# A change to a kernel

A Trainium2 kernel in raw Bass. Each change is traced through the code before it is run; then its result is given, and at the end why.

## The reference

~~~python
import numpy as np
import jax
import jax.numpy as jnp
def _softmax(x, axis=-1):
    return jax.nn.softmax(x, axis=axis)
def _gelu(x):
    return jax.nn.gelu(x, approximate=True)
def _silu(x):
    return jax.nn.silu(x)
def _sigmoid(x):
    return jax.nn.sigmoid(x)
def _layernorm(x, axis=-1, eps=1e-05):
    m = jnp.mean(x, axis=axis, keepdims=True)
    v = jnp.var(x, axis=axis, keepdims=True)
    return (x - m) / jnp.sqrt(v + eps)
def _scatter_add(tgt, idx, src, axis=0):
    return tgt.at[idx].add(src)
def _segment_sum(src, seg, n):
    return jax.ops.segment_sum(src, seg, n)
kernel_name = 'mk_macaron_d1_jaxref_r4_c71fda'
def setup_inputs(seed: int=0):
    np.random.seed(seed)
    _w = jnp.asarray
    def _L0_attn_setup():
        import jax, jax.numpy as jnp
        import numpy as np
        D_MODEL = 256
        key = jax.random.key(seed)
        kx, kq, kk, kv, ko = jax.random.split(key, 5)
        s = 1.0 / np.sqrt(D_MODEL)
        return {'x': jax.random.normal(kx, (4, 1024, D_MODEL), dtype=jnp.float32), 'W_q': jax.random.normal(kq, (D_MODEL, D_MODEL), dtype=jnp.float32) * s, 'W_k': jax.random.normal(kk, (D_MODEL, D_MODEL), dtype=jnp.float32) * s, 'W_v': jax.random.normal(kv, (D_MODEL, D_MODEL), dtype=jnp.float32) * s, 'W_o': jax.random.normal(ko, (D_MODEL, D_MODEL), dtype=jnp.float32) * s}
    _L0_attn_in = _L0_attn_setup()
    def _L0_ffn_setup():
        import jax, jax.numpy as jnp
        import numpy as np
        B, S, H, FF, E = (4, 1024, 256, 1024, 8)
        EPS = 1e-05
        key = jax.random.key(seed)
        ks = jax.random.split(key, 8)
        std = 0.02
        return {'x': jax.random.normal(ks[0], (B, S, H), jnp.float32), 'norm_weight': jnp.ones((H,), jnp.float32), 'router_w': jax.random.normal(ks[1], (E, H), jnp.float32) * std, 'router_b': jnp.zeros((E,), jnp.float32), 'fc1_w': jax.random.normal(ks[2], (E, FF, H), jnp.float32) * std, 'fc1_b': jnp.zeros((E, FF), jnp.float32), 'fc2_w': jax.random.normal(ks[3], (E, H, FF), jnp.float32) * std, 'fc2_b': jnp.zeros((E, H), jnp.float32)}
    _L0_ffn_in = _L0_ffn_setup()
    _d = {'L0_attn_x': _L0_attn_in['x'], 'L0_attn_W_q': _L0_attn_in['W_q'], 'L0_attn_W_k': _L0_attn_in['W_k'], 'L0_attn_W_v': _L0_attn_in['W_v'], 'L0_attn_W_o': _L0_attn_in['W_o'], 'L0_ffn_norm_weight': _L0_ffn_in['norm_weight'], 'L0_ffn_router_w': _L0_ffn_in['router_w'], 'L0_ffn_router_b': _L0_ffn_in['router_b'], 'L0_ffn_fc1_w': _L0_ffn_in['fc1_w'], 'L0_ffn_fc1_b': _L0_ffn_in['fc1_b'], 'L0_ffn_fc2_w': _L0_ffn_in['fc2_w'], 'L0_ffn_fc2_b': _L0_ffn_in['fc2_b']}
    _x0 = _d['L0_attn_x']
    _d['L0_attn_x'] = jax.random.normal(jax.random.fold_in(jax.random.key(seed), 1), (32, 512, 256), dtype=_x0.dtype)
    del _x0
    return _d
def reference(L0_attn_x, L0_attn_W_q, L0_attn_W_k, L0_attn_W_v, L0_attn_W_o, L0_ffn_norm_weight, L0_ffn_router_w, L0_ffn_router_b, L0_ffn_fc1_w, L0_ffn_fc1_b, L0_ffn_fc2_w, L0_ffn_fc2_b):
    def _L0_attn_ref(x, W_q, W_k, W_v, W_o):
        import jax, jax.numpy as jnp
        import numpy as np
        D_MODEL = 256
        B, T, D = x.shape
        q = jnp.einsum('btd,ed->bte', x, W_q)
        k = jnp.einsum('btd,ed->bte', x, W_k)
        v = jnp.einsum('btd,ed->bte', x, W_v)
        scale = 1.0 / jnp.sqrt(jnp.asarray(D, x.dtype))
        scores = jnp.einsum('bqd,bkd->bqk', q, k) * scale
        causal = jnp.tril(jnp.ones((T, T), dtype=bool))
        scores = jnp.where(causal, scores, -jnp.inf)
        att = jax.nn.softmax(scores, axis=-1)
        y = jnp.einsum('bqk,bkd->bqd', att, v)
        out = jnp.einsum('btd,ed->bte', y, W_o)
        return out
    def _L0_ffn_ref(x, norm_weight, router_w, router_b, fc1_w, fc1_b, fc2_w, fc2_b):
        import jax, jax.numpy as jnp
        import numpy as np
        B, S, H, FF, E = (4, 1024, 256, 1024, 8)
        EPS = 1e-05
        b, s, h = x.shape
        T = b * s
        e = router_w.shape[0]
        cap = T // e
        x_flat = x.reshape(T, h)
        xn = x_flat * jax.lax.rsqrt(jnp.mean(x_flat * x_flat, axis=-1, keepdims=True) + EPS) * norm_weight
        logits = xn @ router_w.T + router_b
        probs = jax.nn.softmax(logits, axis=-1)
        gates, idx = jax.lax.top_k(probs.T, cap)
        xe = xn[idx]
        hmid = jnp.einsum('ech,efh->ecf', xe, fc1_w) + fc1_b[:, None, :]
        hmid = jax.nn.gelu(hmid, approximate=False)
        ye = jnp.einsum('ecf,ehf->ech', hmid, fc2_w) + fc2_b[:, None, :]
        flat_idx = idx.reshape(-1)
        weighted = (ye * gates[..., None]).reshape(-1, h)
        out = jnp.zeros((T, h), x.dtype).at[flat_idx].add(weighted)
        gate_sums = jnp.zeros((T, 1), x.dtype).at[flat_idx].add(gates.reshape(-1, 1))
        out = out / jnp.maximum(gate_sums, 1e-09)
        return out.reshape(b, s, h)
    x = L0_attn_x
    x = x + 0.5 * _L0_ffn_ref(_layernorm(x, axis=-1), L0_ffn_norm_weight, L0_ffn_router_w, L0_ffn_router_b, L0_ffn_fc1_w, L0_ffn_fc1_b, L0_ffn_fc2_w, L0_ffn_fc2_b)
    x = x + _L0_attn_ref(_layernorm(x, axis=-1), L0_attn_W_q, L0_attn_W_k, L0_attn_W_v, L0_attn_W_o)
    x = x + 0.5 * _L0_ffn_ref(_layernorm(x, axis=-1), L0_ffn_norm_weight, L0_ffn_router_w, L0_ffn_router_b, L0_ffn_fc1_w, L0_ffn_fc1_b, L0_ffn_fc2_w, L0_ffn_fc2_b)
    return x
_drawn_inputs = setup_inputs
def setup_inputs(seed=0):
    import zlib
    import numpy as np
    out = dict(_drawn_inputs(seed))
    spreads = {'L0_ffn_norm_weight': (1.0, 0.2),
     'L0_ffn_router_b': (0.0, 0.525),
     'L0_ffn_fc1_b': (0.0, 0.276),
     'L0_ffn_fc2_b': (0.0, 0.1)}
    factors = {}
    for name, (base, spread) in spreads.items():
        noise = np.random.default_rng([zlib.crc32(name.encode()), seed]).standard_normal(out[name].shape)
        drawn = base * np.exp(spread * noise) if base else spread * noise
        out[name] = jnp.asarray(drawn.astype(out[name].dtype))
    for name, factor in factors.items():
        out[name] = (out[name] * factor).astype(out[name].dtype)
    return out
~~~

## The kernel

This version passes the check below. Parts that the changes do not touch are left out, as marked.

~~~python
from contextlib import ExitStack
import concourse.bass as bass
from concourse import mybir
from concourse.alu_op_type import AluOpType as ALU
F32 = mybir.dt.float32
F16 = mybir.dt.float16
BF16 = mybir.dt.bfloat16
I32 = mybir.dt.int32
U32 = mybir.dt.uint32
U8 = mybir.dt.uint8
I16 = mybir.dt.int16
ACT = mybir.ActivationFunctionType
AX = mybir.AxisListType
class Steps:
    def __init__(self, engine, sem):
        self.engine, self.sem, self.n = engine, sem, 0
    def done(self, instruction):
        instruction.then_inc(self.sem, 1)
        self.n = self.n + 1
    def sync(self):
        self.engine.wait_ge(self.sem, self.n)
# ... lines 22 to 43 stand in the diff
    B, S, D = x.shape
    T = B * S
    NE, _, FF = fc1_t.shape
    CAP = T // NE
    NT = T // P
    KD = D // P
    KF = FF // P
    TG = S // P
    NG = T // S
    NC = CAP // S
    SLOTS = CAP // P
    FC1 = (2, 3, 7)
    EPS = 1e-5
    WS = 64.0
    HS = 16.0
    YS = WS * HS
    SCORE = 1.0 / (D ** 0.5 * WS)
# ... lines 61 to 67 left out
    RING = 4
    WIDE = 8
    LEAD = 7
    assert KD == 2 and TG == 4 and NC == 4 and PER * NE == P and NT == P
    xf = x.rearrange("b s d -> (b s) d")
    outf = out.rearrange("b s d -> (b s) d")
    x1_d = nc.dram_tensor("x1_d", [T, D], F32).ap()
    z_d = nc.dram_tensor("z_d", [T, D], F32).ap()
    gate_d = nc.dram_tensor("gate_d", [NE * T, 1], F32).ap()
    def group(d, g):
        return d.rearrange("(g j p) d -> g p j d", p=P, j=TG)[g]
    def packed(d, g):
        return d.rearrange("(g p j) d -> g p j d", p=P, j=TG)[g]
    ctx = ExitStack()
    with ctx:
        def sb(name, shape, dt, stack=ctx):
            return stack.enter_context(nc.sbuf_tensor(name, shape, dt))
        def sem(name):
            return ctx.enter_context(nc.semaphore(name))
        ident = sb("ident", [P, P], F32)
# ... lines 88 to 94 stand in the diff
        iota_i = sb("iota_i", [P, P], I32)
        slot_row = sb("slot_row", [P, SLOTS * P], F16)
        slot_id = sb("slot_id", [P, SLOTS], F32)
        first_row = sb("first_row", [P, NE, 1], F32)
# ... lines 99 to 101 left out
        part_i = sb("part_i", [P, 1], I32)
# ... lines 103 to 110 stand in the diff
        b1 = sb("b1", [P, NE, KF], F32)
# ... lines 112 to 126 left out
        ffn = ExitStack()
        w1_st = sb("w1_st", [P, KD, FF], F32, ffn)
        w2_st = sb("w2_st", [P, KF, D], F32, ffn)
        b2_st = sb("b2_st", [P, D], F32, ffn)
        w1_h = sb("w1_h", [P, 2, KD, FF], F16, ffn)
# ... lines 132 to 140 stand in the diff
        counts = sb("counts", [P, NE, P], F16, ffn)
        counts_now = sb("counts_now", [P, P], F16, ffn)
# ... lines 143 to 146 left out
        seen = sb("seen", [P, NC, P], F16, ffn)
        found = sb("found", [P, SLOTS], F32, ffn)
# ... lines 149 to 156 stand in the diff
        xs = sb("xs", [P, TG, 2, D], F16, shared)
        xt = sb("xt", [P, 2, 2, KD, S], F16, shared)
# ... lines 159 to 161 left out
        ys = sb("ys", [P, 2, TG, D], F32, shared)
# ... lines 163 to 177 left out
        count = sb("count", [P, 3], F32, rout)
# ... lines 179 to 196 left out
        att = ExitStack()
        wst = sb("wst", [P, 4, KD, D], F32, att)
        xin = sb("xin", [P, WIDE, TG, D], F32, att)
        zz = sb("zz", [P, 2, TG, D], F32, att)
        zt_h = sb("zt_h", [P, 2, KD, S], F16, att)
# ... lines 202 to 209 stand in the diff
        x2 = sb("x2", [P, 2, TG, D], F32, att)
        z2 = sb("z2", [P, 2, TG, D], F32, att)
        zr = sb("zr", [P, TG, 2, D], F16, att)
        zc = sb("zc", [P, 3, 2, KD, S], F16, att)
        z2r = sb("z2r", [P, TG, 2, D], F16, att)
        z2c = sb("z2c", [P, 2, 2, KD, S], F16, att)
        nmax = sb("nmax", [P, TG], F32, att)
        nbias = sb("nbias", [P, TG], F32, att)
        rsum = sb("rsum", [P, 2, TG], F32, att)
        rinv = sb("rinv", [P, TG], F32, att)
        att.close()
        ps = [ctx.enter_context(nc.psum_tensor(f"ps{i}", [P, 2, 512], F32)) for i in range(4)]
        def bank(i):
            return ps[i // 2][:, i % 2, :]
        s_phase = sem("s_phase")
# ... lines 225 to 228 left out
        s_in = [sem(f"s_in{i}") for i in range(WIDE)]
        s_mv, s_scale, s_z = sem("s_mv"), sem("s_scale"), sem("s_z")
        s_zst = [sem("s_zst0"), sem("s_zst1")]
        s_x2st = [sem("s_x2st0"), sem("s_x2st1")]
        s_tp, s_th, s_tl = sem("s_tp"), sem("s_th"), sem("s_tl")
        s_lg, s_lge = sem("s_lg"), sem("s_lge")
        s_copy = sem("s_copy")
        s_passed = [sem("s_passed0"), sem("s_passed1")]
# ... lines 237 to 246 left out
        s_xe = [sem("s_xe0"), sem("s_xe1")]
        s_sc = [sem("s_sc0"), sem("s_sc1")]
# ... lines 249 to 255 stand in the diff
        s_ptp, s_pth, s_ptl = sem("s_ptp"), sem("s_pth"), sem("s_ptl")
        s_o, s_x2 = sem("s_o"), sem("s_x2")
        s_u, s_uh, s_ul = sem("s_u"), sem("s_uh"), sem("s_ul")
        s_v, s_vh, s_vl = sem("s_v"), sem("s_vh"), sem("s_vl")
        s_zrh, s_zrl, s_zc = sem("s_zrh"), sem("s_zrl"), sem("s_zc")
        s_z2h, s_z2l, s_z2c = sem("s_z2h"), sem("s_z2l"), sem("s_z2c")
# ... lines 262 to 269 stand in the diff
        ENGINES = 5
        def stage_end(engine, k):
            engine.drain().then_inc(s_phase, 1)
            engine.wait_ge(s_phase, ENGINES * k)
        @block.sync
        def _(sp):
# ... lines 276 to 280 left out
            def attention_weights():
                for dst, src in ((wst[:, 0], wq.rearrange("(k p) e -> p k e", p=P)),
                                 (wst[:, 1], wk.rearrange("(k p) e -> p k e", p=P)),
                                 (wst[:, 2], wv.rearrange("(k p) e -> p k e", p=P)),
                                 (wst[:, 3], wo_t.rearrange("(k p) e -> p k e", p=P))):
                    sp.dma_start(dst, src).then_inc(s_wst, 16)
            def scan_turns(i):
# ... lines 288 to 300 stand in the diff
            for u in range(2):
                sp.wait_ge(s_zst[u], 16 * (NG // 2))
# ... lines 303 to 314 left out
                def columns(n):
                    wait(sp, s_h, KF * (n - 1))
                    for t in range(TG):
                        sp.wait_ge(s_xsl, TG * n + t + 1)
                        sp.dma_start_transpose(xt[:, n % 2, :, :, t * P:(t + 1) * P].rearrange("p h k s -> p (h k) s"),
                                               xs[:, t].rearrange("p h d -> p (h d)")).then_inc(s_xt[n % 2], 16)
# ... lines 321 to 339 left out
            def x_in(c):
                wait(sp, s_x2, TG * (c - WIDE + 1))
                sp.dma_start(xin[:, c % WIDE], group(x1_d, c)).then_inc(s_in[c % WIDE], 16)
            def columns(dst, src, done):
                for t in range(TG):
# ... lines 345 to 364 stand in the diff
                att_turn(c)
            for u in range(2):
                sp.wait_ge(s_x2st[u], 16 * (NG // 2))
# ... lines 368 to 372 left out
        def _(pool):
            steps = Steps(pool, s_pool)
            pool.memset(ident[:, :], 0.0)
# ... lines 376 to 388 stand in the diff
                pool.affine_select(out=m[:, :], in_=m[:, :], compare_op=ALU.not_equal, fill=1.0, base=0,
                                   pattern=[[-1, P]], channel_multiplier=1)
            pool.affine_select(out=causal[:, :], in_=causal[:, :], compare_op=ALU.is_ge, fill=-1e30, base=0,
# ... lines 392 to 401 stand in the diff
            pool.tensor_copy(one_two_three[:, :], iota_i[:, 1:4]).then_inc(s_const, 1)
            pool.iota(slot_row[:, :], pattern=[[1, SLOTS * P]], base=0, channel_multiplier=0, allow_small_or_imprecise_dtypes=True)
# ... lines 404 to 418 left out
            def scan_turns(i):
                for w in range(WIDE // 2):
# ... lines 421 to 427 stand in the diff
                steps.link(pool.tensor_tensor(gate[:, :, :], mask[:, :, :], p_r[:, :, :], ALU.mult))
# ... lines 429 to 437 left out
            def ffn_rows(layer, rows, acc):
                N0, E0 = layer * NC * NE, layer * NE
                LAST = NC * NE
                def gather(n):
                    E, c = divmod(n, NC)
                    pool.wait_ge(s_idx, E + 1)
                    wait(pool, s_xsl, TG * (n - 1))
                    pool.sem_inc(s_passed[0], 1)
# ... lines 446 to 452 stand in the diff
                    wait(pool, s_ys, TG * NC * (E - 1))
                    pool.sem_inc(s_passed[0], 1)
                    for t in range(TG):
                        k = TG * c + t
                        pool.indirect_dma_start(weight[:, E % 2, k:k + 1], None, gate_d,
# ... lines 458 to 467 stand in the diff
                gather(N0 + 1)
# ... lines 469 to 473 left out
                for m in range(LAST + 1):
# ... lines 475 to 477 left out
                    if m >= 1:
# ... lines 479 to 489 stand in the diff
                    row_factors(2 + r % 2, 1).then_inc(s_scale2, 1)
                if on(z):
                    pool.wait_ge(s_zrh, z + 1)
                    pool.tensor_tensor(zr[:, :, 1, :], zz[:, z % 2], zr[:, :, 0, :], ALU.subtract).then_inc(s_zrl, 1)
                if on(c):
# ... lines 495 to 509 stand in the diff
            def copy(dst, src, **kw):
                return act.activation(dst, src, ACT.Copy, **kw)
# ... lines 512 to 517 left out
            def attention_weights():
                act.wait_ge(s_gm, 1)
                for n, dst in enumerate((g_h, m_h)):
                    for k in range(KD):
                        last = copy(dst[:, k, :], bank(4 + n)[:, k * D:(k + 1) * D], scale=WS)
                last.then_inc(s_gmh, 1)
# ... lines 524 to 533 left out
            def scan_turns(i):
                for w in range(WIDE // 2):
                    act.wait_ge(s_scale, (WIDE // 2) * i + (w + 1))
                    for v in range(2):
                        g = WIDE * i + (2 * w + v)
                        wait(act, s_tp, KD * (g - 1))
                        wait(act, s_zst[v], 8 * WIDE * i + 16 * w)
# ... lines 541 to 547 stand in the diff
                act.wait_ge(s_route, 3 * layer + 1)
                act.activation(logits[:, :, :], logits[:, :, :], ACT.Exp).then_inc(s_exp, 1)
# ... lines 550 to 567 left out
            def ffn(layer):
# ... lines 569 to 596 left out
                def y_out(n, t):
                    E, c = divmod(n, NC)
                    k = TG * c + t
# ... lines 600 to 607 stand in the diff
                rows_hi(N0)
# ... lines 609 to 625 left out
                                w2_hi(ahead, t)
# ... lines 627 to 633 stand in the diff
            def pth(a, q):
                act.wait_ge(s_ptp, TG * a + (q + 1))
                wait(act, s_o, TG * a + (q - 1))
                copy(pt_h[:, q % 2, 0:P * (q + 1)], bank(6 + q % 2)[:, 0:P * (q + 1)]).then_inc(s_pth, 1)
            def rows(dst, src, at, part):
                for t in part:
# ... lines 640 to 685 stand in the diff
            route(1)
# ... lines 687 to 689 left out
        def _(dve):
# ... lines 691 to 700 left out
            def attention_weights():
                dve.wait_ge(s_gmh, 1)
                for n, (lo, hi) in enumerate(((g_l, g_h), (m_l, m_h))):
                    for k in range(KD):
                        dve.scalar_tensor_tensor(lo[:, k, :], bank(4 + n)[:, k * D:(k + 1) * D], WS, hi[:, k, :], ALU.mult, ALU.subtract)
            def stats(src, turn):
                for t in range(TG):
                    steps.done(dve.bn_stats(bst[:, turn, t, :], src[:, t, :]))
                steps.sync()
                dve.sem_inc(s_passed[1], 1)
                for t in range(TG):
                    last = dve.bn_aggr(mv[:, turn, t, :], bst[:, turn, t, :])
                return last
# ... lines 714 to 717 left out
            def group_logits(g, b, earlier=0):
                dve.wait_ge(s_lg, g + (earlier + 1))
                dve.scalar_tensor_tensor(logits[:, bass.ds(g * TG, TG), :], bank(b)[:, 0:TG * NE].rearrange("p (t e) -> p t e", t=TG), 1.0 / WS,
                                         rb[:, :].unsqueeze(1).broadcast_to([P, TG, NE]), ALU.mult, ALU.add).then_inc(s_lge, 1)
            def scan_turns(i):
                for w in range(WIDE // 2):
# ... lines 724 to 729 left out
                    for v in range(2):
                        if on(g + v - 6):
# ... lines 732 to 738 stand in the diff
                if g < NG + 4:
# ... lines 740 to 859 left out
            def lists(e, E):
                for u in range(2):
                    wait(dve, s_sc[u], 16 * TG * (NC // 2) * (E - 1))
# ... lines 863 to 875 stand in the diff
                def rows_lo(n):
# ... lines 877 to 879 left out
                def hidden_lo(n, f):
                    dve.wait_ge(s_hh, KF * n + f + 1)
                    dve.scalar_tensor_tensor(hid_l[:, n % 2, f, :], hf[:, f % HF, :], HS, hid_h[:, n % 2, f, :],
                                             ALU.mult, ALU.subtract).then_inc(s_hl, 1)
                def w1_lo(E, k):
                    dve.wait_ge(s_w1h, KD * E + k + 1)
                    dve.scalar_tensor_tensor(w1_l[:, E % 2, k, :], w1_st[:, k, :], nws[:, k:k + 1], w1_h[:, E % 2, k, :],
# ... lines 887 to 897 stand in the diff
                    dve.scalar_tensor_tensor(flat(w2_l[:, E % 2, part, :]), flat(w2_st[:, part, :]), WS, flat(w2_h[:, E % 2, part, :]),
                                             ALU.mult, ALU.subtract).then_inc(s_w2, 1)
# ... lines 900 to 906 left out
                rows_lo(N0)
# ... lines 908 to 922 stand in the diff
                            if c < 2 and t % 2 == 1:
# ... lines 924 to 931 left out
                                w2_lo(ahead, t)
# ... lines 933 to 940 stand in the diff
            def ptl(a, q):
# ... lines 942 to 944 left out
            def residual(a, q, v, ring):
# ... lines 946 to 951 left out
                dve.wait_ge(s_o, TG * a + (q + 1))
# ... lines 953 to 959 stand in the diff
                    if q == 0:
                        wait(dve, s_prob, TG * a)
# ... lines 962 to 995 stand in the diff
            route(1)
# ... lines 997 to 999 left out
        def _(pe):
            def split3(dst, lhs, rhs, first=True, last=True):
                (lh, ll), (rh, rl) = lhs, rhs
                pe.matmul(dst, lh, rh, start=first, stop=False)
                pe.matmul(dst, lh, rl, start=False, stop=False)
                return pe.matmul(dst, ll, rh, start=False, stop=last)
            pe.wait_ge(s_const, 1)
            def attention_weights():
                pe.wait_ge(s_wst, 16 * 4)
                for a, c, b in ((0, 1, 4), (2, 3, 5)):
                    for m in range(KD):
                        for k in range(KD):
# ... lines 1012 to 1022 stand in the diff
                    for k in range(KD):
# ... lines 1024 to 1026 left out
                return last
# ... lines 1028 to 1034 stand in the diff
                logit_products(6 + v, zt_h[:, v], zt_l[:, v]).then_inc(s_lg, 1)
            def scan_turns(i):
                for u in range(RING):
                    g = RING * i + u
# ... lines 1039 to 1048 stand in the diff
                pe.wait_ge(s_route, 3 * layer + 2)
# ... lines 1050 to 1067 left out
            def ffn(layer):
# ... lines 1069 to 1081 left out
                def fc2(n, t):
                    E = n // NC
                    if t == 0:
# ... lines 1085 to 1098 stand in the diff
                        pe.wait_ge(s_tiles, E + 1)
# ... lines 1100 to 1138 left out
            def values(a, q):
                pe.wait_ge(s_ptl, TG * a + q + 1)
                if q == 0:
# ... lines 1142 to 1148 stand in the diff
                pe.wait_ge(s_zc, 16 * TG * (f + 1))
                wait(pe, s_vl, KD * (f - 1) + (m + 1))
                for k in range(KD):
                    last = split3(ps[2][:, m, :], (g_h[:, k, m * P:(m + 1) * P], g_l[:, k, m * P:(m + 1) * P]),
                                  (zc[:, f % 3, 0, k, :], zc[:, f % 3, 1, k, :]), k == 0, k == KD - 1)
                last.then_inc(s_u, 1)
            def v_part(f, h):
                pe.wait_ge(s_ul, KD * f + (h + 1))
                for t in (2 * h, 2 * h + 1):
                    for k in range(KD):
                        cols = slice(t * P, (t + 1) * P)
                        last = split3(ps[2][:, h, (t % 2) * D:(t % 2 + 1) * D], (zc[:, f % 3, 0, k, cols], zc[:, f % 3, 1, k, cols]),
# ... lines 1161 to 1188 stand in the diff
                    pe.wait_ge(s_lge, NG + l)
                    logit_products(7, z2c[:, l % 2, 0], z2c[:, l % 2, 1]).then_inc(s_lg, 1)
# ... lines 1191 to 1224 left out
~~~

## The check

Each version is built for the chip and then run in the instruction-level simulator with its race detector on. The run must end, and the outputs must be finite and agree with the reference within bounds. A version can fail by a data race, a semaphore race, a deadlock, NaN or inf, wrong values, a read of memory that it has not written, or a refusal by the build. The simulator fills memory that was never written with NaN and refuses most reads of bytes that still belong to an earlier tile.

## Change 1, to the kernel above

~~~diff
--- before.py
+++ after.py
@@ -22,22 +22,8 @@
     def link(self, instruction):
         self.done(instruction)
         self.sync()
-def repeat(engine, steps, body, count, last=None, once=None):
-    start = steps.n
-    body(0)
-    per = steps.n - start
-    if once:
-        once()
-        start = steps.n - per
-    end = count - 1 if last else count
-    with engine.Fori(1, end) as i:
-        steps.n = i * per + start
-        body(i)
-    steps.n = start + end * per
-    if last:
-        last(end)
 def wait(engine, sem, value):
-    if not isinstance(value, int) or value > 0:
+    if value > 0:
         engine.wait_ge(sem, value)
 def macaron(nc, x, wq, wk, wv, wo_t, norm_w, router_t, router_b, fc1_t, fc1_b, fc2_t, fc2_b, out):
     P = 128
@@ -88,7 +74,6 @@
         ident_b = sb("ident_b", [P, P], BF16)
         causal = sb("causal", [P, P], BF16)
         ones = sb("ones", [P, P], F32)
-        ones_h = sb("ones_h", [P, P], F16)
         before = sb("before", [P, P], F32)
         apart = sb("apart", [P, P], I32)
         same_expert = sb("same_expert", [P, P], F32)
@@ -103,8 +88,6 @@
         minus_half = sb("minus_half", [P, 2, TG], F32)
         eps = sb("eps", [P, 2, TG], F32)
         minus_one = sb("minus_one", [P, 2, TG], F32)
-        pick0 = sb("pick0", [P, 1], F32)
-        pick1 = sb("pick1", [P, 1], F32)
         nw = sb("nw", [P, KD], F32)
         nws = sb("nws", [P, KD], F32)
         rb = sb("rb", [P, NE], F32)
@@ -132,9 +115,8 @@
         w1_l = sb("w1_l", [P, 2, KD, FF], F16, ffn)
         w2_h = sb("w2_h", [P, 2, KF, D], F16, ffn)
         w2_l = sb("w2_l", [P, 2, KF, D], F16, ffn)
-        b2_h = sb("b2_h", [P, D], F16, ffn)
-        b2_l = sb("b2_l", [P, D], F16, ffn)
-        b2_r = sb("b2_r", [P, 2, D], F16, ffn)
+        b2_now = sb("b2_now", [P, 2, D], F32, ffn)
+        yb = sb("yb", [P, TG, D], F32, ffn)
         gate = sb("gate", [P, NE, P], F32, ffn)
         gsum = sb("gsum", [P, NE // 2, P], F32, ffn)
         ginv = sb("ginv", [P, P], F32, ffn)
@@ -149,8 +131,6 @@
         tok_f = sb("tok_f", [P, SLOTS], F32, ffn)
         tok = sb("tok", [P, 2, SLOTS], I32, ffn)
         gate_at = sb("gate_at", [P, 2, SLOTS], I32, ffn)
-        row_at = sb("row_at", [P, 2, SLOTS], I32, ffn)
-        row_bits = sb("row_bits", [P, 2, SLOTS], I32, ffn)
         weight = sb("weight", [P, 2, SLOTS], F32, ffn)
         shared = ExitStack()
         xe = sb("xe", [P, 2, TG, D], F32, shared)
@@ -202,8 +182,8 @@
         zt_l = sb("zt_l", [P, 2, KD, S], F16, att)
         u_h = sb("u_h", [P, KD, S], F16, att)
         u_l = sb("u_l", [P, KD, S], F16, att)
-        v_h = sb("v_h", [P, TG, D], F16, att)
-        v_l = sb("v_l", [P, TG, D], F16, att)
+        v_h = sb("v_h", [P, 2, TG, D], F16, att)
+        v_l = sb("v_l", [P, 2, TG, D], F16, att)
         pr = sb("pr", [P, TG, S], F32, att)
         pt_h = sb("pt_h", [P, 2, S], F16, att)
         pt_l = sb("pt_l", [P, 2, S], F16, att)
@@ -249,7 +229,7 @@
         s_xt = [sem("s_xt0"), sem("s_xt1")]
         s_xsh, s_xsl = sem("s_xsh"), sem("s_xsl")
         s_h, s_gelu, s_hh, s_hl = sem("s_h"), sem("s_gelu"), sem("s_hh"), sem("s_hl")
-        s_y, s_ys = sem("s_y"), sem("s_ys")
+        s_y, s_yb, s_ys = sem("s_y"), sem("s_yb"), sem("s_ys")
         s_tiles, s_pick, s_seen = sem("s_tiles"), sem("s_pick"), sem("s_seen")
         s_idx, s_b2 = sem("s_idx"), sem("s_b2")
         s_s, s_max, s_prob = sem("s_s"), sem("s_max"), sem("s_prob")
@@ -262,8 +242,8 @@
         s_aux, s_trp = sem("s_aux"), sem("s_trp")
         s_mv2, s_scale2, s_z2 = sem("s_mv2"), sem("s_scale2"), sem("s_z2")
         def on(g):
-            return not isinstance(g, int) or 0 <= g < NG
-        DEPTH = 6
+            return 0 <= g < NG
+        DEPTH = 7
         def flat(t):
             return t.rearrange("p a b -> p (a b)")
         block = ctx.enter_context(nc.Block())
@@ -288,13 +268,16 @@
                 for u in range(WIDE):
                     g = WIDE * i + u
                     wait(sp, s_z, g - WIDE + 1)
-                    sp.dma_start(xin[:, u], group(xf, g)).then_inc(s_in[u], 16)
+                    sp.dma_start(xin[:, u], packed(xf, g)).then_inc(s_in[u], 16)
                     if on(g - LEAD):
                         z_out(g - LEAD, (u - LEAD) % 2)
             def z_out(g, v):
                 sp.wait_ge(s_z, g + 1)
                 sp.dma_start(packed(z_d, g), zz[:, v]).then_inc(s_zst[v], 16)
-            repeat(sp, steps, scan_turns, NG // WIDE, once=attention_weights)
+            for i in range(NG // WIDE):
+                scan_turns(i)
+                if i == 0:
+                    attention_weights()
             for g in range(NG - LEAD, NG):
                 z_out(g, g % 2)
             sp.dma_start(x1_d.rearrange("(a b) d -> a (b d)", b=8), xf.rearrange("(a b) d -> a (b d)", b=8)).then_inc(s_copy, 16)
@@ -345,20 +328,21 @@
                     sp.dma_start_transpose(dst[:, :, :, t * P:(t + 1) * P].rearrange("p h k s -> p (h k) s"),
                                            src[:, t].rearrange("p h d -> p (h d)")).then_inc(done, 16)
             def att_turn(c):
-                z, r = c - 1, c - 4
+                z, r, d = c - 1, c - 5, c - 6
                 if on(c + 2):
                     x_in(c + 2)
+                if on(r):
+                    sp.wait_ge(s_x2, TG * (r + 1))
+                    sp.dma_start(group(outf, r), x2[:, r % 2]).then_inc(s_x2st[r % 2], 16)
+                if on(d):
+                    sp.wait_ge(s_z2l, d + 1)
+                    wait(sp, s_lg, NG + d - 1)
+                    columns(z2c[:, d % 2], z2r, s_z2c)
+                    sp.dma_start(group(z_d, d), z2[:, d % 2]).then_inc(s_zst[d % 2], 16)
                 if on(z):
                     sp.wait_ge(s_zrl, z + 1)
                     wait(sp, s_s, TG * (z - 2))
                     columns(zc[:, z % 3], zr, s_zc)
-                if on(r):
-                    sp.wait_ge(s_x2, TG * (r + 1))
-                    sp.dma_start(group(outf, r), x2[:, r % 2]).then_inc(s_x2st[r % 2], 16)
-                    sp.wait_ge(s_z2l, r + 1)
-                    wait(sp, s_lg, NG + r - 1)
-                    columns(z2c[:, r % 2], z2r, s_z2c)
-                    sp.dma_start(packed(z_d, r), z2[:, r % 2]).then_inc(s_zst[r % 2], 16)
             x_in(0)
             x_in(1)
             for c in range(NG + DEPTH):
@@ -376,13 +360,10 @@
             pool.memset(ident_b[:, :], 0.0)
             pool.memset(causal[:, :], 0.0)
             pool.memset(ones[:, :], 1.0)
-            pool.memset(ones_h[:, :], 1.0)
             pool.memset(before[:, :], 1.0)
             pool.memset(minus_half[:, :, :], -0.5)
             pool.memset(minus_one[:, :, :], -1.0)
             pool.memset(eps[:, :, :], EPS)
-            pool.memset(pick0[:, :], 0.0)
-            pool.memset(pick1[:, :], 0.0)
             pool.iota(iota_i[:, :], pattern=[[1, P]], base=0, channel_multiplier=0)
             steps.link(pool.iota(part_i[:, :], pattern=[[0, 1]], base=0, channel_multiplier=1))
             for m in (ident, ident_b):
@@ -392,10 +373,6 @@
                                pattern=[[-1, P]], channel_multiplier=1)
             pool.affine_select(out=before[:, :], in_=before[:, :], compare_op=ALU.is_gt, fill=0.0, base=0,
                                pattern=[[1, P]], channel_multiplier=-1)
-            pool.affine_select(out=pick0[:, :], in_=pick0[:, :], compare_op=ALU.not_equal, fill=1.0, base=0,
-                               pattern=[[0, 1]], channel_multiplier=1)
-            pool.affine_select(out=pick1[:, :], in_=pick1[:, :], compare_op=ALU.not_equal, fill=1.0, base=-1,
-                               pattern=[[0, 1]], channel_multiplier=1)
             pool.iota(apart[:, :], pattern=[[1, P]], base=P, channel_multiplier=-1)
             pool.memset(limits[:, 0:2], float(CAP))
             pool.memset(limits[:, 2:3], float(2 * CAP - T))
@@ -421,7 +398,8 @@
                     pool.wait_ge(s_mv, (WIDE // 2) * i + (w + 1))
                     wait(pool, s_z, WIDE * i + 2 * (w - 1))
                     row_factors(2 * w % RING, 2).then_inc(s_scale, 1)
-            repeat(pool, steps, scan_turns, NG // WIDE)
+            for i in range(NG // WIDE):
+                scan_turns(i)
             stage_end(pool, 1)
             def gate_sums(layer):
                 pool.wait_ge(s_mask, layer + 1)
@@ -446,7 +424,7 @@
                     for t in range(TG):
                         k = TG * c + t
                         pool.indirect_dma_start(xe[:, n % 2, t, :], None, rows,
-                                                bass.IndirectOffsetOnAxis(ap=row_at[:, E % 2, k:k + 1].bitcast(U32), axis=0)).then_inc(s_xe[n % 2], 16)
+                                                bass.IndirectOffsetOnAxis(ap=tok[:, E % 2, k:k + 1].bitcast(U32), axis=0)).then_inc(s_xe[n % 2], 16)
                 def weights(n):
                     E, c = divmod(n, NC)
                     pool.wait_ge(s_idx, E + 1)
@@ -458,10 +436,11 @@
                                                 bass.IndirectOffsetOnAxis(ap=gate_at[:, E % 2, k:k + 1].bitcast(U32), axis=0)).then_inc(s_weight[c], 16)
                 def scatter(n):
                     E, c = divmod(n, NC)
-                    pool.wait_ge(s_ys, TG * (n + 1))
-                    pool.sem_inc(s_passed[0], 1)
                     for t in range(TG):
                         k = TG * c + t
+                        if t == 0 or n == N0 + LAST - 1:
+                            pool.wait_ge(s_ys, TG * (n + 1) if n < N0 + LAST - 1 else TG * n + t + 1)
+                            pool.sem_inc(s_passed[0], 1)
                         pool.indirect_dma_start(acc, bass.IndirectOffsetOnAxis(ap=tok[:, E % 2, k:k + 1].bitcast(U32), axis=0),
                                                 ys[:, n % 2, t, :], None, compute_op=ALU.add).then_inc(s_sc[n % 2], 16)
                 gather(N0)
@@ -479,11 +458,15 @@
                         scatter(N0 + m - 1)
                 for u in range(2):
                     pool.wait_ge(s_sc[u], 16 * TG * (NC // 2) * NE * (layer + 1))
+                pool.sem_inc(s_phase, 1)
             gate_sums(0)
             ffn_rows(0, z_d, x1_d)
-            stage_end(pool, 2)
+            pool.wait_ge(s_phase, ENGINES * 2)
             def att_turn(c):
-                z, r = c - 1, c - 4
+                z, r, d = c - 1, c - 5, c - 6
+                if on(d):
+                    pool.wait_ge(s_z2h, d + 1)
+                    pool.tensor_tensor(z2r[:, :, 1, :], z2[:, d % 2], z2r[:, :, 0, :], ALU.subtract).then_inc(s_z2l, 1)
                 if on(r):
                     pool.wait_ge(s_mv2, r + 1)
                     wait(pool, s_z2, r - 1)
@@ -495,15 +478,12 @@
                     pool.wait_ge(s_mv, c + (NG // 2 + 1))
                     wait(pool, s_z, c + (NG - 1))
                     row_factors(c % 2, 1).then_inc(s_scale, 1)
-                if on(r):
-                    pool.wait_ge(s_z2h, r + 1)
-                    pool.tensor_tensor(z2r[:, :, 1, :], z2[:, r % 2], z2r[:, :, 0, :], ALU.subtract).then_inc(s_z2l, 1)
             for c in range(NG + DEPTH):
                 att_turn(c)
             stage_end(pool, 3)
             gate_sums(1)
             ffn_rows(1, z_d, outf)
-            stage_end(pool, 4)
+            pool.wait_ge(s_phase, ENGINES * 4)
         @block.scalar
         def _(act):
             steps = Steps(act, s_act)
@@ -541,7 +521,10 @@
                         normalise(zz[:, v], xin[:, 2 * w + v], (2 * w + v) % RING).then_inc(s_z, 1)
                         if on(g - 1):
                             th(g - 1, (v - 1) % 2)
-            repeat(act, steps, scan_turns, NG // WIDE, once=attention_weights)
+            for i in range(NG // WIDE):
+                scan_turns(i)
+                if i == 0:
+                    attention_weights()
             th(NG - 1, (NG - 1) % 2)
             stage_end(act, 1)
             def route(layer):
@@ -600,8 +583,8 @@
                     if t == 0:
                         act.wait_ge(s_weight[c], 16 * TG * (E + 1))
                         wait(act, s_sc[n % 2], 16 * TG * (n // 2))
-                    act.wait_ge(s_y, TG * n + t + 1)
-                    copy(ys[:, n % 2, t, :], bank(4 + t % 2)[:, 0:D], scale=weight[:, E % 2, k:k + 1]).then_inc(s_ys, 1)
+                    act.wait_ge(s_yb, TG * n + t + 1)
+                    copy(ys[:, n % 2, t, :], yb[:, t, :], scale=weight[:, E % 2, k:k + 1]).then_inc(s_ys, 1)
                 act.activation(warm[:, :], nws[:, 0:1], ACT.Gelu)
                 for k in range(KD):
                     w1_hi(E0, k)
@@ -627,7 +610,7 @@
             route(0)
             ffn(0)
             stage_end(act, 2)
-            v_flat_h = v_h.rearrange("p (h t) d -> p h (t d)", h=KD)
+            v_flat_h = v_h.rearrange("p v (h t) d -> p v h (t d)", h=KD)
             def hi_half(ready, n, dst, done, k):
                 act.wait_ge(ready, KD * n + (k + 1))
                 copy(dst[:, k, :], bank(4 + k)).then_inc(done, 1)
@@ -640,46 +623,52 @@
                     last = act.activation(dst[:, t, :], src[:, t, :], ACT.Identity, bias=zb[:, at, t:t + 1], scale=zs[:, at, t:t + 1])
                 return last
             def att_turn(c):
-                z, f, a, r = c - 1, c - 2, c - 3, c - 4
-                if on(a):
-                    for q in range(TG):
-                        act.wait_ge(s_max, TG * a + (q + 1))
-                        wait(act, s_ptp, TG * (a - 1) + (q + 1))
-                        if q == 0:
-                            wait(act, s_x2, TG * (a - 1))
-                        act.activation(pr[:, q, 0:P * (q + 1)], bank(q)[:, 0:P * (q + 1)], ACT.Exp,
-                                       bias=nbias[:, q:q + 1], scale=SCORE, accum_out=rsum[:, a % 2, q:q + 1]).then_inc(s_prob, 1)
+                z, f, a, r, d = c - 1, c - 3, c - 4, c - 5, c - 6
+                def exponent(q):
+                    act.wait_ge(s_max, TG * a + (q + 1))
+                    wait(act, s_ptp, TG * (a - 1) + (q + 1))
+                    if q == 0:
+                        wait(act, s_x2, TG * (a - 1))
+                    act.activation(pr[:, q, 0:P * (q + 1)], bank(q)[:, 0:P * (q + 1)], ACT.Exp,
+                                   bias=nbias[:, q:q + 1], scale=SCORE, accum_out=rsum[:, a % 2, q:q + 1]).then_inc(s_prob, 1)
+                if on(a):
+                    hi_half(s_v, a, v_flat_h[:, a % 2], s_vh, 1)
+                    exponent(0)
+                    exponent(1)
+                if on(d):
+                    act.wait_ge(s_z2, d + 1)
+                    wait(act, s_z2c, 16 * TG * d)
+                    copy(z2r[:, :, 0, :], z2[:, d % 2]).then_inc(s_z2h, 1)
+                if on(a):
+                    exponent(2)
+                    exponent(3)
+                if on(f):
+                    hi_half(s_u, f, u_h, s_uh, 0)
+                if on(a):
                     pth(a, 0)
+                    pth(a, 1)
                 if on(z):
                     act.wait_ge(s_scale, z + (NG // 2 + 1))
                     wait(act, s_zrl, z - 1)
                     rows(zz[:, z % 2], xin[:, z % WIDE], z % 2, (0, 1))
-                if on(a):
-                    pth(a, 1)
+                if on(f):
+                    hi_half(s_u, f, u_h, s_uh, 1)
+                if on(a):
+                    pth(a, 2)
                 if on(z):
                     rows(zz[:, z % 2], xin[:, z % WIDE], z % 2, (2, 3)).then_inc(s_z, 1)
                 if on(f):
-                    hi_half(s_u, f, u_h, s_uh, 0)
-                if on(a):
-                    pth(a, 2)
+                    hi_half(s_v, f, v_flat_h[:, f % 2], s_vh, 0)
+                if on(a):
+                    pth(a, 3)
                 if on(z):
                     act.wait_ge(s_z, z + (NG + 1))
                     wait(act, s_zc, 16 * TG * z)
                     copy(zr[:, :, 0, :], zz[:, z % 2]).then_inc(s_zrh, 1)
-                if on(a):
-                    pth(a, 3)
-                if on(f):
-                    hi_half(s_u, f, u_h, s_uh, 1)
                 if on(r):
                     act.wait_ge(s_scale2, r + 1)
                     wait(act, s_zst[r % 2], 16 * (NG // 2) + 16 * (r // 2))
                     rows(z2[:, r % 2], x2[:, r % 2], 2 + r % 2, range(TG)).then_inc(s_z2, 1)
-                    act.wait_ge(s_z2, r + 1)
-                    wait(act, s_z2c, 16 * TG * r)
-                    copy(z2r[:, :, 0, :], z2[:, r % 2]).then_inc(s_z2h, 1)
-                if on(f):
-                    hi_half(s_v, f, v_flat_h, s_vh, 0)
-                    hi_half(s_v, f, v_flat_h, s_vh, 1)
             for c in range(NG + DEPTH):
                 att_turn(c)
             stage_end(act, 3)
@@ -732,7 +721,8 @@
                             group_logits(g + v - 6, 6 + v)
                         if on(g + v - 4):
                             tl(g + v - 4, v)
-            repeat(dve, steps, scan_turns, NG // WIDE)
+            for i in range(NG // WIDE):
+                scan_turns(i)
             attention_weights()
             for g in range(NG, NG + 6):
                 group_logits(g - 6, 6 + g % 2)
@@ -863,13 +853,8 @@
                 for c in range(NC):
                     wait(dve, s_weight[c], 16 * TG * (E - 1))
                 dve.wait_ge(s_seen, NC * (E + 1))
-                link(dve.tensor_copy(tok[:, E % 2], tok_f[:, :]))
-                steps.done(dve.tensor_scalar(gate_at[:, E % 2], tok_f[:, :], first_row[:, e, :], None, ALU.add))
-                steps.done(dve.tensor_scalar(row_bits[:, 0, :], tok[:, E % 2], 7, TG - 1, ALU.arith_shift_right, ALU.bitwise_and))
-                steps.done(dve.tensor_scalar(row_bits[:, 1, :], tok[:, E % 2], P - 1, 2, ALU.bitwise_and, ALU.logical_shift_left))
-                link(dve.tensor_scalar(row_at[:, E % 2], tok[:, E % 2], -S, None, ALU.bitwise_and))
-                link(dve.tensor_tensor(row_bits[:, 0, :], row_bits[:, 0, :], row_bits[:, 1, :], ALU.bitwise_or))
-                dve.tensor_tensor(row_at[:, E % 2], row_at[:, E % 2], row_bits[:, 0, :], ALU.bitwise_or).then_inc(s_idx, 1)
+                dve.tensor_copy(tok[:, E % 2], tok_f[:, :])
+                dve.tensor_scalar(gate_at[:, E % 2], tok_f[:, :], first_row[:, e, :], None, ALU.add).then_inc(s_idx, 1)
             def ffn(layer):
                 N0, E0 = layer * NC * NE, layer * NE
                 LAST = NC * NE
@@ -887,11 +872,13 @@
                                              ALU.mult, ALU.subtract).then_inc(s_w1, 1)
                 def b2_rows(E):
                     dve.wait_ge(s_b2d, 16 * (E + 1))
-                    wait(dve, s_y, TG * NC * (E - 1))
-                    link(dve.tensor_scalar(b2_h[:, :], b2_st[:, :], YS, None, ALU.mult))
-                    link(dve.scalar_tensor_tensor(b2_l[:, :], b2_st[:, :], YS, b2_h[:, :], ALU.mult, ALU.subtract))
-                    link(dve.tensor_scalar(b2_h[:, :], b2_h[:, :], pick0[:, :], None, ALU.mult))
-                    dve.scalar_tensor_tensor(b2_r[:, E % 2], b2_l[:, :], pick1[:, :], b2_h[:, :], ALU.mult, ALU.add).then_inc(s_b2, 1)
+                    dve.tensor_scalar(b2_now[:, E % 2], b2_st[:, :], YS, None, ALU.mult).then_inc(s_b2, 1)
+                def y_bias(n, t):
+                    dve.wait_ge(s_y, TG * n + t + 1)
+                    wait(dve, s_ys, TG * (n - 1) + t + 1)
+                    if n % NC == 0 and t == 0:
+                        dve.wait_ge(s_b2, n // NC + 1)
+                    dve.tensor_tensor(yb[:, t, :], bank(4 + t % 2)[:, 0:D], b2_now[:, n // NC % 2], ALU.add).then_inc(s_yb, 1)
                 def w2_lo(E, h):
                     dve.wait_ge(s_w2h, 4 * E + h + 1)
                     part = slice(h * KF // 4, (h + 1) * KF // 4)
@@ -908,15 +895,18 @@
                 b2_rows(E0)
                 for h in range(4):
                     w2_lo(E0, h)
-                for m in range(LAST):
+                for m in range(LAST + 1):
                     n = N0 + m
                     ahead, c = n // NC + 1, n % NC
                     more = ahead < E0 + NE
                     if more and c == 0:
                         tiles(ahead - E0, ahead)
                     for t in range(TG):
-                        hidden_lo(n, 2 * t)
-                        hidden_lo(n, 2 * t + 1)
+                        if m < LAST:
+                            hidden_lo(n, 2 * t)
+                            hidden_lo(n, 2 * t + 1)
+                        if m >= 1:
+                            y_bias(n - 1, t)
                         if t == 0 and m + 1 < LAST:
                             rows_lo(n + 1)
                         if more:
@@ -933,8 +923,8 @@
             route(0)
             ffn(0)
             stage_end(dve, 2)
-            v_flat_h = v_h.rearrange("p (h t) d -> p h (t d)", h=KD)
-            v_flat_l = v_l.rearrange("p (h t) d -> p h (t d)", h=KD)
+            v_flat_h = v_h.rearrange("p v (h t) d -> p v h (t d)", h=KD)
+            v_flat_l = v_l.rearrange("p v (h t) d -> p v h (t d)", h=KD)
             def lo_half(ready, n, dst, hi, done, k):
                 dve.wait_ge(ready, KD * n + (k + 1))
                 dve.tensor_tensor(dst[:, k, :], bank(4 + k), hi[:, k, :], ALU.subtract).then_inc(done, 1)
@@ -953,7 +943,7 @@
                 dve.scalar_tensor_tensor(x2[:, v, q, :], bank(q)[:, 0:D], rinv[:, q:q + 1], xin[:, ring, q, :],
                                          ALU.mult, ALU.add).then_inc(s_x2, 1)
             def att_turn(c):
-                f, a, l = c - 2, c - 3, c - 5
+                f, a, r, l = c - 3, c - 4, c - 5, c - 7
                 v, ring = a % 2, a % WIDE
                 def biases(q):
                     dve.wait_ge(s_s, TG * a + (q + 1))
@@ -962,34 +952,40 @@
                     link(dve.tensor_reduce(nmax[:, q:q + 1], bank(q)[:, 0:P * (q + 1)], AX.X, ALU.max, negate=True))
                     dve.tensor_scalar(nbias[:, q:q + 1], nmax[:, q:q + 1], SCORE, None, ALU.mult).then_inc(s_max, 1)
                 if on(a):
-                    for q in range(TG):
-                        biases(q)
-                    lo_half(s_vh, a, v_flat_l, v_flat_h, s_vl, 0)
-                    lo_half(s_vh, a, v_flat_l, v_flat_h, s_vl, 1)
-                if on(l - 1):
-                    group_logits(l - 1, 7, NG)
+                    biases(0)
+                    lo_half(s_vh, a, v_flat_l[:, v], v_flat_h[:, v], s_vl, 1)
+                    biases(1)
+                if on(r):
+                    dve.wait_ge(s_x2, TG * (r + 1))
+                    wait(dve, s_scale2, r - 1)
+                    stats(x2[:, r % 2], 2 + r % 2).then_inc(s_mv2, 1)
+                if on(a):
+                    biases(2)
+                    biases(3)
+                if on(l):
+                    group_logits(l, 7, NG)
+                if on(f):
+                    lo_half(s_uh, f, u_l, u_h, s_ul, 0)
                 if on(a):
                     ptl(a, 0)
                     ptl(a, 1)
                 if on(f):
-                    lo_half(s_uh, f, u_l, u_h, s_ul, 0)
+                    lo_half(s_uh, f, u_l, u_h, s_ul, 1)
                 if on(a):
                     residual(a, 0, v, ring)
                     ptl(a, 2)
                     residual(a, 1, v, ring)
+                if on(f):
+                    lo_half(s_vh, f, v_flat_l[:, f % 2], v_flat_h[:, f % 2], s_vl, 0)
+                if on(a):
                     ptl(a, 3)
                 if on(c):
                     dve.wait_ge(s_in[c % WIDE], 16 * (NG // WIDE + c // WIDE + 1))
                     wait(dve, s_scale, c + (NG // 2 - 1))
                     stats(xin[:, c % WIDE], c % 2).then_inc(s_mv, 1)
-                if on(f):
-                    lo_half(s_uh, f, u_l, u_h, s_ul, 1)
                 if on(a):
                     residual(a, 2, v, ring)
                     residual(a, 3, v, ring)
-                    dve.wait_ge(s_x2, TG * (a + 1))
-                    wait(dve, s_scale2, a - 1)
-                    stats(x2[:, v], 2 + a % 2).then_inc(s_mv2, 1)
             for c in range(NG + DEPTH):
                 att_turn(c)
             stage_end(dve, 3)
@@ -1012,11 +1008,15 @@
                             last = pe.matmul(bank(b)[:, m * D:(m + 1) * D], wst[:, a, k, m * P:(m + 1) * P], wst[:, c, k, :],
                                              start=(k == 0), stop=(k == KD - 1))
                 last.then_inc(s_gm, 1)
-            def transposes(dst, src, done, free):
+            def in_tiles(z, t):
+                return z[:, t * P:(t + 1) * P]
+            def in_runs(z, t):
+                return z.rearrange("d (p j) -> d j p", j=TG)[:, t]
+            def transposes(dst, src, done, free, tokens=in_tiles):
                 for k in range(KD):
                     free(k)
                     for t in range(TG):
-                        last = pe.transpose(dst[:, k, t * P:(t + 1) * P], src[:, t, k * P:(k + 1) * P], ident[:, :])
+                        last = pe.transpose(tokens(dst[:, k, :], t), src[:, t, k * P:(k + 1) * P], ident[:, :])
                     last.then_inc(done, 1)
             def logit_products(b, hi, lo):
                 for t in range(TG):
@@ -1028,7 +1028,7 @@
             pe.wait_ge(s_split, 1)
             def tz(g, v):
                 pe.wait_ge(s_z, g + 1)
-                transposes(ps[v], zz[:, v], s_tp, lambda k: wait(pe, s_tl, KD * (g - 2) + (k + 1)))
+                transposes(ps[v], zz[:, v], s_tp, lambda k: wait(pe, s_tl, KD * (g - 2) + (k + 1)), in_runs)
             def lg(g, v):
                 pe.wait_ge(s_tl, KD * (g + 1))
                 wait(pe, s_lge, g - 1)
@@ -1039,10 +1039,10 @@
                     tz(g, u % 2)
                     if on(g - 1):
                         lg(g - 1, (u - 1) % 2)
-            scan_turns(0)
-            attention_weights()
-            with pe.Fori(1, NG // RING) as i:
+            for i in range(NG // RING):
                 scan_turns(i)
+                if i == 0:
+                    attention_weights()
             lg(NG - 1, (NG - 1) % 2)
             stage_end(pe, 1)
             def route(layer):
@@ -1085,14 +1085,12 @@
                         pe.wait_ge(s_hl, KF * (n + 1))
                         if n % NC == 0:
                             pe.wait_ge(s_w2, 4 * (E + 1))
-                            pe.wait_ge(s_b2, E + 1)
-                    wait(pe, s_ys, TG * n + t - 1)
+                    wait(pe, s_yb, TG * n + t - 1)
                     dst = bank(4 + t % 2)[:, 0:D]
-                    pe.matmul(dst, ones_h[:, :], b2_r[:, E % 2, :], start=True, stop=False)
                     for f in range(KF):
                         cols = slice(t * P, (t + 1) * P)
                         last = split3(dst, (hid_h[:, n % 2, f, cols], hid_l[:, n % 2, f, cols]), (w2_h[:, E % 2, f, :], w2_l[:, E % 2, f, :]),
-                                      False, f == KF - 1)
+                                      f == 0, f == KF - 1)
                     last.then_inc(s_y, 1)
                 def pick(E, q):
                     if q == 0:
@@ -1142,7 +1140,7 @@
                     pe.wait_ge(s_vl, KD * (a + 1))
                 for k in range(q + 1):
                     cols = slice(k * P, (k + 1) * P)
-                    last = split3(bank(q)[:, 0:D], (pt_h[:, q % 2, cols], pt_l[:, q % 2, cols]), (v_h[:, k, :], v_l[:, k, :]),
+                    last = split3(bank(q)[:, 0:D], (pt_h[:, q % 2, cols], pt_l[:, q % 2, cols]), (v_h[:, a % 2, k, :], v_l[:, a % 2, k, :]),
                                   k == 0, k == q)
                 last.then_inc(s_o, 1)
             def u_part(f, m):
@@ -1161,28 +1159,30 @@
                                       (m_h[:, k, :], m_l[:, k, :]), k == 0, k == KD - 1)
                 last.then_inc(s_v, 1)
             def att_turn(c):
-                f, a, l = c - 2, c - 3, c - 5
+                f, a, l = c - 3, c - 4, c - 6
                 if on(a):
                     for q in range(TG):
                         scores(a, a % 3, q)
-                if on(a):
-                    pt(a, 0)
                 if on(f):
                     u_part(f, 0)
                 if on(a):
+                    pt(a, 0)
                     pt(a, 1)
+                if on(f):
+                    u_part(f, 1)
+                if on(a):
                     values(a, 0)
                     pt(a, 2)
                     values(a, 1)
-                    pt(a, 3)
-                if on(f):
-                    u_part(f, 1)
-                if on(a):
-                    values(a, 2)
-                    values(a, 3)
                 if on(f):
                     v_part(f, 0)
+                if on(a):
+                    pt(a, 3)
+                    values(a, 2)
+                if on(f):
                     v_part(f, 1)
+                if on(a):
+                    values(a, 3)
                 if on(l):
                     pe.wait_ge(s_ptl, TG * min(a + 1, NG))
                     pe.wait_ge(s_z2c, 16 * TG * (l + 1))
~~~

### Trace

1. Hunks in order.
 - `repeat` goes; `wait` and `on` take plain ints; stage-1 loops unroll.
 - `ones_h`, `pick0`, `pick1`, `b2_h/l/r`, `row_at`, `row_bits` go; `b2_now`, `yb`, `s_yb` come; `v_h`, `v_l` get two slots; `DEPTH` is 7.
 - SP: stage 1 loads `packed(xf, g)`; stage 3 adds `d = c - 6`, r becomes c-5, and z2 is stored with `group`.
 - Pool: gathers use `tok`, the last scatter waits per t, and `sem_inc(s_phase, 1)` replaces two drains.
 - ACT: `y_out` reads `yb`; the attention turn is reordered.
 - DVE: `lists` is shorter; `y_bias` is new, with one extra trip; the attention turn is reordered.
 - PE: stage-1 transposes write strided columns, the bias matmul goes, and the attention turn is reordered.

2. Does every index still name the right token? Stage 1 now has xin[p, j] = token 512g+4p+j, and `packed(z_d, g)` stores it to row 512g+4p+j, so z_d is in natural order. `in_runs` sends source tile t, partition p, to column 4p+t of `dst[:, k, :]`. Column m is then token 512g+m, and logit tile t keeps token 512g+128t+p on partition p, as before. In stage 3, x1_d is loaded with `group` and z2 is stored with `group`, which is natural again. Gathering with `tok` therefore matches. The old bit shuffle undid a permutation that no longer exists.

3. Is the strided transpose output legal? It is fp32 with step 4 along the free dimension and stays in one bank. The Trainium skill's PSUM page restricts 1- and 2-byte transposes (pairs of slots), not fp32. Each start clears bits, not data, so four interleaved transposes keep their values.

4. Unrolled scans. For g=8i+2w+v, `8 * WIDE * i + 16 * w` = 16(4i+w), the stores already made from slot v. `z_out(g - 7, (u-7)%2)` has the right parity. The weight loads still follow trip 0 on SP and ACT, and trip 0 on PE. Steps counts grow naturally.

5. `lists`: `tok` is written by a copy with no increment, then `gate_at` carries `s_idx`. Both are DVE instructions. The VectorE page says the next op does not start until the pipe empties, and the PSUM page says the queue is strict FIFO, so the second completion follows the first. Neither reads the other. Reusing slot E%2 waits on `s_sc` for expert E-2, whose scatters depend on its gathers through xe, y and ys.

6. Bias. Is b2_st filled on every partition? Its load is left out. The old path took the high half from row 0 and the low half from row 1 of `b2_st`, and read all 128 rows, so at least rows 0 and 1 held the same vector; this fits a broadcast load. The scale YS matches the product scale WS*HS.

7. y banks: fc2(n,t) reuses the bank of (n,t-2), index 4n+t-2, so count 4n+t-1 on `s_yb` is right. y_bias(n,t) rewrites `yb[:, t]` after `s_ys` >= 4(n-1)+t+1, the read of (n-1,t). ACT waits `s_yb` 4n+t+1. Trip m=LAST does y_bias(N0+31, 0..3) and makes `more` false. `n // NC % 2` groups as (n//NC)%2. `s_b2` is awaited at each expert's first tile.

8. Could b2_rows(ahead) overwrite the slot of expert E-1 before y_bias of its last chunk? y_bias for that chunk runs at c=0, t=0..3. The call site of b2_rows(ahead) is left out. ACT's order of y_out(n-1,t) against the hidden work of chunk n is also left out; DVE needs hh(n,2t+1) before y_bias(n-1,t). These two remain unproven.

9. Phase and scatter. Pool waits both `s_sc` in full, then adds 1 to `s_phase`, then waits 10 (later 20). One Pool increment per stage remains. On the last chunk, t=0..3 waits 4n+1..4n+4, each covering its own `ys` tile.

10. Attention, middle turn c=14: z=13, f=11, a=10, r=9, d=8, PE l=8, DVE l=7.
 - u(11,0) writes bank 4 after `s_vl` >= 21, v(10,0) subtracted last turn. u(11,1) needs 22, given after DVE biases(0), which needs ACT's first instruction of the turn and PE's v_part(10,1) of turn 13.
 - v_part(11,h) needs `s_ul` 23/24. Half 0 comes after biases(3), half 1 after ptl(10,1). ACT's two `s_uh` halves are fed by u_part before pt(10,0) and after pt(10,1). No cycle.
 - u_h and u_l are rewritten only after all scores(10): ACT has passed `s_max` 44 and DVE `s_s` 44.
 - v_h slot 1 for f=11 was read by values(9), issued earlier on PE than v_part(11,0), whose `s_v` ACT awaits. The TensorE page states that matmuls complete in program order.
 - s_vh order is (10,1), (11,0), counts 22, 23, as `KD * n + k + 1` demands.

11. Can PE, ACT and DVE lock in the tail of the turn? values(10,0) needs ptl(10,0); pth(10,2) needs `s_o` 41; residual(10,0) follows. v_part(11,0) comes after values(10,1), then ACT hi, DVE lo, pt(10,3), pth, ptl(10,3), values(10,2), v_part(11,1), values(10,3). Each wait points to something already issued.

12. zc: columns(13) writes slot 1, last used by chunk 10, with `s_s` >= 44: scores(10) complete, after v_part(10) on PE. Those scores do not need chunk 13. xin: x_in(16) waits `s_x2` 36, residual(8), and slot 0 held chunk 8. Live chunks 10..16 are seven of eight slots.

13. z2 path: z2h(8) waits `s_z2` 9 (turn 13) and `s_z2c` 16*4*8, all transposes of 7, so a later group never mixes into that count. Pool subtracts, then SP transposes after `s_lg` NG+7, logits(6), free slot 0. z2(9) waits the store of 7. Pool order z2h, mv2, zrh, mv matches ACT and DVE. x2 stats moved to r=9 with slot 3 throughout, and `s_scale2` >= 8 frees it.

14. Bank 7: logits(8) wait `s_ptl` 44 and `s_lge` NG+8, given by DVE's logits(7) this turn before ptl. The distance l=a-2 is unchanged, so pt's unseen wait still fits. Ends: PE l=31 at c=37 with min 32; DVE l=31 at c=38, the last trip of range(39). First trips skip negative indices; a=0 at c=4 finds v(0,0) from c=3.

15. Space: ffn grows by about 3.8 KiB, att by 4 KiB. Printed att buffers total about 127 KiB and ffn with shared about 135 KiB, well below 208 KiB even with the unseen ones.

16. Weighing: no printed line gives a fault. The riskiest new access is the two-slot v pipeline sharing banks 4 and 5 with u, closed by `wait(pe, s_vl, KD * (f - 1) + (m + 1))`. The residual doubt is step 8. The forecast is a pass.

Verdict before the run: it passes the check (chance of passing: 85 in 100).

### Result

The version passed the check. It also gave the right result on a Trainium2 chip.

## Why change 1 passed

A near version gave wrong values:

~~~text
output 0 (32, 512, 256): relative error 6.631e-02 (under 2e-2 is asked for); farthest at (24, 172, 109): 0.43096521496772766 for 0.9093546867370605
~~~

From that version to this one:

~~~diff
--- before.py
+++ after.py
@@ -339,5 +339,5 @@
                     wait(sp, s_lg, NG + d - 1)
                     columns(z2c[:, d % 2], z2r, s_z2c)
-                    sp.dma_start(packed(z_d, d), z2[:, d % 2]).then_inc(s_zst[d % 2], 16)
+                    sp.dma_start(group(z_d, d), z2[:, d % 2]).then_inc(s_zst[d % 2], 16)
                 if on(z):
                     sp.wait_ge(s_zrl, z + 1)
~~~

The easiest place to break is the row order of `z_d`. Before, both `packed` stores put token 512g+128j+p in row 512g+4p+j, and the bit arithmetic behind `row_at` undid that in the gather. Now the gather uses `tok` directly, so `z_d` must be in natural order for both FFN layers. Stage 1 gets this from `packed(xf, g)` with the `packed` store: token 512g+4p+j returns to its own row, and `in_runs` restores the logit order on PE. Stage 3 loads `group(x1_d, c)`, so its store must be `sp.dma_start(group(z_d, d), z2[:, d % 2])`.

The near version kept `packed(z_d, d)` there. The second FFN then gathered another token's normalised row. For the reported position 172 (j=1, p=44), row 172 holds 4·43+0, the row of token 43. Only offsets 0 and 511 of each 512 map to themselves. Routing, gates and scatter still used the right token, and only the `0.5 *` FFN term went wrong, so the values stay finite with relative error 6.631e-02. The rule comes from the code: store and gather must use one row map.

The trace in hindsight. The forecast was right. Step 2 decided it, by following both stages to natural rows. Step 15 is false: "about 135 KiB" for ffn with shared is about 93 KiB from the printed buffers, and "about 127 KiB" for att is about 124. Step 12 is false in "Live chunks 10..16 are seven": the wait for 36 frees only chunk 8, so 9..16 can be live, eight of eight, still without collision. Step 5 leaned on the pipe flush, although the same page says that it is not a data-visibility fence; the order of the two completions rests on the strict FIFO queue. Steps 6 and 8 rested on left-out lines (the `b2_st` load and the call of `b2_rows`), step 14 on pt's unseen wait; the pass settles them for these runs.

To carry over. When a change drops an index permutation from a gather, check every stage that stores the gathered buffer: each load and store pair must leave row r holding token r.
